# A change to a kernel

A Trainium2 kernel in raw Bass. Each change is traced through the code before it is run; then its result is given, and at the end why.

## The inputs

The reference program's inputs, by name, type and shape:

~~~text
L0_attn_x: float32 [2, 1024, 512]
L0_attn_Wq: float32 [512, 512]
L0_attn_bq: float32 [512]
L0_attn_Wk: float32 [512, 512]
L0_attn_bk: float32 [512]
L0_attn_Wv: float32 [512, 512]
L0_attn_bv: float32 [512]
L0_attn_Wo: float32 [512, 512]
L0_attn_bo: float32 [512]
L0_ffn_gate_w: float32 [1408, 512]
L0_ffn_up_w: float32 [1408, 512]
L0_ffn_down_w: float32 [512, 1408]
L0_ffn_gate_s: float32 [1408]
L0_ffn_up_s: float32 [1408]
L0_ffn_down_s: float32 [512]
~~~

## The kernel

This version passes the check below. Parts that the changes do not touch are left out, as marked.

~~~python
from contextlib import ExitStack
import concourse.bass as bass
from concourse import mybir
ALU = mybir.AluOpType
ACT = mybir.ActivationFunctionType
AX_X = mybir.AxisListType.X
F32 = mybir.dt.float32
F32R = mybir.dt.float32r
BF16 = mybir.dt.bfloat16
I32 = mybir.dt.int32
P = 128
NB, S, H = 2, 1024, 512
NH, D = 16, 32
INTER = 1408
KC = H // P
IT = INTER // P
CH = 512
CC = S // CH
TJ = CH // P
KT = S // P
HEADS = NB * NH
HALF = P // (D // 2)
VW = 2 * D
SCALE = float(1.0 / (D ** 0.5))
LN_EPS = 1e-5
NEG = -1e30
SHIFT = 55.0
SLOTS = 4
K_DOT = 3 * D
K_ALL = K_DOT + 3
HI_ROWS = ((0, 2), (0, 4))
LO_ROWS = (4, 2)
S_PIECES = []
# ... lines 34 to 41 left out
M_ENTRY = 4
M_AFTER = 2
LO_AT = 32
S_BANKS = [[piece] for piece in S_PIECES[:-2]] + [S_PIECES[-2:]]
S_BANKS.insert(M_ENTRY, [])
ST_PIECES = [(0, 0, 512, 0), (0, 512, 512, 512), (1, 128, 384, 128), (1, 512, 512, 512),
             (2, 256, 384, 256), (2, 640, 384, 640), (7, 768, 256, 896), (3, 384, 384, 384), (3, 768, 256, 768),
             (6, 768, 256, 768), (4, 512, 512, 512), (5, 640, 384, 640)]
NPC = len(ST_PIECES)
NS = NPC - 1
assert len(S_BANKS) == NPC
EARLY_QK = (0, 0, 1, 1, 1, 1, 1, 1)
EARLY_V = (2, 4, 5, 6)
EARLY = [(0, i) for i in range(NPC) if i != M_ENTRY] + [(1, i) for i in range(NPC)]
assert sum(EARLY_QK + EARLY_V) == len(EARLY)
def s_before(entry):
    return entry - (entry > M_ENTRY)
P_STRIDE = S + P
P_SIZE = KT // 2 * P_STRIDE
P_OFF = [kt * P_STRIDE if 2 * kt < KT else (KT - kt) * S for kt in range(KT)]
P_LOW = max(i for i, piece in enumerate(ST_PIECES) if 2 * piece[0] < KT)
PAIRS = HEADS // 2
GROUPS = HEADS // 4
PV_AFTER = ((3, 9), (3, 9))
TEST_AFTER = (4, 4)
PV_GROUPS = [
    (0, [[("vl", 0)], [("vl", 1)], [("vl", 2)], [("vl", 3)]]),
    (1, [[("v", 0), ("w", 4)], [("v", 1), ("l", None)], [("v", 2), ("l", 4)], [("v", 3), ("l", 5)], [("w", 5)]]),
    (2, [[("v", 0), ("w", 6)], [("v", 1), ("l", None)], [("v", 2), ("l", 4)]]),
    (2, [[("v", 3), ("l", 5)], [("v", 4), ("l", 6)], [("v", 5), ("l", 7)], [("w", 7)]]),
]
PV_TAIL = [
    PV_GROUPS[0],
    (1, [[("vl", kt)] for kt in range(6)]),
    (2, [[("vl", kt)] for kt in range(4)]),
    (2, [[("vl", kt)] for kt in range(4, 8)]),
]
assert len(PV_GROUPS) == len(PV_TAIL) == len(PV_AFTER[0]) + len(PV_AFTER[1])
PV_FIRST = {("vl", 0, 0), ("vl", 1, 0), ("vl", 2, 0), ("v", 1, 0), ("w", 1, 4), ("v", 2, 0), ("w", 2, 6)}
PV_LAST = {("vl", 0, 3), ("vl", 1, 5), ("vl", 2, 7), ("v", 1, 3), ("l", 1, 5), ("w", 1, 5), ("v", 2, 5), ("l", 2, 7), ("w", 2, 7)}
PARTS = 3
PART_DONE = (2, 4, 4)
QW = 256
def part_done(part, pairs):
    return PART_DONE[part] * pairs if part == 0 or pairs < PAIRS else PART_DONE[part] * (PAIRS - 1) + 2
SUM_KT = KT // 2
SUM_SLOTS = 3
FFN_COLS = KC * INTER
W_COLS = H // 2
WARM = 9
LATE_STATS = 4
FFN_PIECE = 3 * FFN_COLS // HEADS
assert IT * H == FFN_COLS
def transformer_block(nc, x, wq, wk, wv, wo, bqk, bv, bo, ffn, gs, us, ds, cos, sin, shift_rows, out):
    ctx = ExitStack()
    with ctx:
        def sb(name, shape, dt, scope=ctx):
            return scope.enter_context(nc.sbuf_tensor(name, shape, dt))
        def sem(name):
            return ctx.enter_context(nc.semaphore(name))
        scratch = nc.dram_tensor("qk_scratch", [2, HEADS, D // 2, 6, S], F32, kind="Internal").ap()
        shift_copy = nc.dram_tensor("shift_copy", [1 + K_ALL - K_DOT, SLOTS * S], F32, kind="Internal").ap()
        ffn_copy = nc.dram_tensor("ffn_copy", [P, 3 * FFN_COLS], F32, kind="Internal").ap()
        rec_rows = nc.dram_tensor("rec_rows", [GROUPS, 4, S], F32, kind="Internal").ap()
# ... lines 106 to 127 left out
            o_raw = sb("o_raw", [P, 2, S + 2 * QW], F32, under_xT)
# ... lines 129 to 132 left out
        sb("under_xT_rest", [P, 2 * KC * CH + 64], F32)
        with ExitStack() as under_wo_st:
            w_st = sb("w_st", [P, 2, KC, W_COLS], F32, under_wo_st)
        with ExitStack() as after_wo:
            xst_c = sb("xst_c", [P, TJ, H], F32, after_wo)
        p_sum = sb("p_sum", [P, SUM_SLOTS, S // 2], F32)
        o_w = [sb(f"o_w{k}", [P, S // 2], F32) for k in range(2)]
        bv_sb = o_w[1]
        with ExitStack() as after_v:
            oT_hi = sb("oT_hi", [P, KC, CH], F32R, after_v)
            oT_lo = sb("oT_lo", [P, KC, CH], F32R, after_v)
            xr = sb("xr", [P, CC, TJ, H], F32, after_v)
        with ExitStack() as stage_c2:
            silu = sb("silu", [P, 2, CH], F32, stage_c2)
# ... lines 147 to 150 left out
        v_sb = sb("v_sb", [P, NB, KT, H], F32)
# ... lines 152 to 168 left out
        v_slot = sb("v_slot", [P, SLOTS, KT, VW], F32)
# ... lines 170 to 193 left out
        o_T = sb("o_T", [P, GROUPS, S], F32)
        ps = ctx.enter_context(nc.psum_tensor("ps", [P, 8, 512], F32))
        T_BANK, MM_BANK, FLAG_BANK = 0, 4, 5
        S_BANK, ST_BANK, O_BANK = 0, 4, 7
        S_RING, ST_RING = 4, 3
        M_BANK = S_BANK + M_ENTRY % S_RING
# ... lines 200 to 225 left out
        rot_hi = sem("rot_hi")
        rot_lo = sem("rot_lo")
        scr_out = [sem(f"scr_out{k}") for k in range(2)]
        v_ps = sem("v_ps")
        v_ready = sem("v_ready")
        bv_in = sem("bv_in")
        v_biased = sem("v_biased")
        slot_ones = sem("slot_ones")
        v_copied = sem("v_copied")
        shift_copied = sem("shift_copied")
        q_rows = sem("q_rows")
        k_rows = sem("k_rows")
        row_max_init = sem("row_max_init")
# ... lines 239 to 247 left out
        exp_done = sem("exp_done")
        p_low_masked = sem("p_low_masked")
        p_high_masked = sem("p_high_masked")
        p_sum_step = sem("p_sum_step")
        p_summed = sem("p_summed")
        p_sum_read = sem("p_sum_read")
        pv_part = [sem(f"pv_part{k}") for k in range(PARTS)]
        o_evac = sem("o_evac")
        o_moved = [sem(f"o_moved{k}") for k in range(2)]
# ... lines 257 to 259 left out
        o_joined = sem("o_joined")
# ... lines 261 to 287 left out
        N_CH = NB * CC
        block = ctx.enter_context(nc.Block())
        def stage_a_done(eng):
            eng.wait_ge(v_ready, N_CH * TJ)
            eng.wait_ge(rope_done, 4 * N_CH)
            eng.wait_ge(rot_lo, 4 * N_CH)
            eng.wait_ge(v_ps, N_CH * TJ)
        def stage_c1_done(eng):
            eng.wait_ge(x2_ready, N_CH * TJ)
            eng.wait_ge(o_ps, N_CH * TJ)
        def chunks(eng):
            with eng.Fori(0, NB) as b:
                for cc in range(CC):
                    yield b, cc, b * CC + cc
        def xT_of(n):
            return (xU_hi, xU_lo) if n in (0, 2) else (xT_hi, xT_lo)
        def t_bank(j, n):
            if n < N_CH:
                return T_BANK + j
            return MM_BANK + j if n == N_CH else T_BANK + (j + 2) % TJ
        def o_bank(u, part):
            return (O_BANK, ST_BANK + 2, ST_BANK)[part] if u == PAIRS - 1 else O_BANK
        def rec_of(g):
            if g == GROUPS - 1:
                return rec_last[:, :]
            return o_T[:, GROUPS - 1, :] if g < GROUPS - 2 else k_st[:, (HEADS - 2) % SLOTS, :].bitcast(F32)
        def next_tiles(c, j):
            if c == 0:
                return range(TJ) if j == 2 else ()
            return (2 * j, 2 * j + 1) if j < 2 else ()
        def x2_tile(c, j):
            b, cc = divmod(c, CC)
            return (x2_0, x2_1)[b][:, cc * TJ + j, :]
        @block.sync
        def _(sp):
            def load_x(dst, c):
                b, cc = divmod(c, CC)
                return sp.dma_start(dst, x[b, cc * CH:(cc + 1) * CH, :].rearrange("(j p) h -> p j h", p=P))
# ... lines 326 to 341 left out
            def load_head(t, slot):
                for dst, src in ((q_st, scratch[0]), (k_st, scratch[1])):
                    sp.dma_start(dst[0:K_DOT, slot, :].bitcast(F32), src[t, :, :, :].rearrange("i r s -> (i r) s")).then_inc(head_in[slot], 16)
            sp.dma_start(shift_copy, shift_rows).then_inc(shift_copied, 16)
            def load_late():
                sp.wait_ge(w_lo_done, 4)
                sp.wait_ge(v_lo_done, 2)
                sp.dma_start(bv_sb[:, :], bv.partition_broadcast(P)).then_inc(bv_in, 16)
                sp.wait_ge(shift_copied, 16)
                sp.dma_start(k_st[K_DOT:K_ALL, :, :].rearrange("p t s -> p (t s)").bitcast(F32), shift_copy[1:, :]).then_inc(k_rows, 16)
            for c in range(N_CH):
                b, cc = divmod(c, CC)
                if c == N_CH - 1:
                    sp.wait_ge(v_ps, TJ * c)
                    for k in range(2):
                        sp.wait_ge(scr_out[k], 48 * 2 * CC)
                    for t in range(SLOTS):
                        load_head(t, t)
# ... lines 360 to 373 left out
            def load_max(u):
                sp.wait_ge(max_T, u + 1)
                slot = u % SLOTS
                for part, rows in enumerate((neg_hi_T, neg_lo_T)):
                    sp.dma_start(q_st[K_DOT + part:K_DOT + part + 1, slot, :].bitcast(F32), rows[:, u % 2, :].bitcast(F32)).then_inc(max_in[slot], 16)
            def move_pair(u, heads=range(2)):
                sp.wait_ge(o_evac, PARTS * (u + 1))
                if u == 2:
                    sp.wait_ge(v_biased, N_CH * TJ)
                if u % 2 == 0 and u >= 2:
                    sp.wait_ge(l_out, 16 * (u // 2))
                for a in heads:
                    t = 2 * u + a
                    rows = slice(t % 4 * D, (t % 4 + 1) * D)
                    v_rows, l_rows = slice(VW * a, VW * a + D), slice(VW * a + D, VW * (a + 1))
                    sp.dma_start(o_T[rows, t // 4, :], o_raw[v_rows, u % 2, 0:S]).then_inc(o_moved[u % 2], 16)
                    sp.dma_start(l_cols[:, t % 4, :], o_raw[VW * a + D:VW * a + D + 1, u % 2, 0:S].rearrange("o (p e) -> o p e", e=KT)).then_inc(o_moved[u % 2], 16)
                    sp.dma_start(o_w[t // 4 % 2][rows, :], o_raw[l_rows, u % 2, S:S + 2 * QW]).then_inc(o_moved[u % 2], 16)
            def move_last_pair():
                u = PAIRS - 1
                sp.wait_ge(o_evac, PARTS * PAIRS)
                for a in range(2):
                    row = VW * a + D
                    sp.dma_start(l_cols[:, 2 + a, :], o_raw[row:row + 1, u % 2, 0:S].rearrange("o (p e) -> o p e", e=KT)).then_inc(o_moved[u % 2], 16)
                for a in range(2):
                    sp.dma_start(o_T[(2 + a) * D:(3 + a) * D, GROUPS - 1, :], o_raw[VW * a:VW * a + D, u % 2, 0:S]).then_inc(o_moved[u % 2], 16)
            def store_rec(g):
                sp.wait_ge(l_rec, g + 1)
                sp.dma_start(rec_rows[g].rearrange("h (p e) -> p h e", e=KT), l_cols[:, :, :]).then_inc(l_out, 16)
            def load_rec(g):
                sp.wait_ge(l_out, 16 * (g + 1))
                if g > 0:
                    sp.wait_ge(o_scaled, g)
                if g == GROUPS - 2:
                    sp.wait_ge(st_ps, NPC * (HEADS - 1))
                for h in range(4):
                    sp.dma_start(rec_of(g)[h * D:(h + 1) * D, :], rec_rows[g, h].partition_broadcast(D)).then_inc(rec_in, 16)
            def b_step(t):
                if t % 2 == 0 and t >= 4:
                    move_pair((t - 4) // 2, (0,))
                if t + 1 < HEADS:
                    load_max(t + 1)
                if t % 2 == 0 and t >= 4:
                    move_pair((t - 4) // 2, (1,))
                if t % 4 == 3 and t >= 7:
                    store_rec((t - 7) // 4)
                if t == HEADS - 2:
                    sp.wait_ge(st_ps, NPC * t)
                    sp.dma_start(wo_st[:, :, :], wo).then_inc(wo_in, 16)
                cols = slice(t * FFN_PIECE, (t + 1) * FFN_PIECE)
                if t == 0:
                    stage_a_done(sp)
                else:
                    sp.wait_ge(flag_done, 2 * t)
                sp.dma_start(flag_st[:, :], ffn[:, cols]).then_inc(flag_in, 16)
                sp.dma_start(ffn_copy[:, cols], ffn[:, cols]).then_inc(ffn_copied, 16)
                if t == HEADS - 1:
                    sp.wait_ge(pv_part[2], part_done(2, PAIRS - 1))
                    sp.dma_start(bo_sb[:, :], bo.partition_broadcast(P)).then_inc(c_in, 16)
                    sp.dma_start(ds_sb[:, :], ds.partition_broadcast(P)).then_inc(c_in, 16)
                    sp.wait_ge(v_copied, HEADS)
                    load_x(xr[:, 0, :, :], 0).then_inc(xr_in[0], 16)
                if t % 4 == 3 and t >= 7:
                    load_rec((t - 7) // 4)
                if t + SLOTS == NH:
                    for k in range(2):
                        sp.wait_ge(scr_out[k], 48 * 2 * N_CH)
                if t + SLOTS < HEADS:
                    sp.wait_ge(st_ps, NPC * (t + 1))
                    load_head(t + SLOTS, t % SLOTS)
# ... lines 444 to 446 left out
            move_pair(PAIRS - 2)
            sp.wait_ge(pv_part[2], part_done(2, PAIRS))
            move_last_pair()
            store_rec(GROUPS - 1)
# ... lines 451 to 453 left out
            def load_ffn(m, dst, done):
                sp.dma_start(dst[:, :, :].rearrange("p a n -> p (a n)").bitcast(F32), ffn_copy[:, m * FFN_COLS:(m + 1) * FFN_COLS]).then_inc(done, 16)
            load_ffn(0, wg_sb, gate_in)
            for k in range(CC):
                sp.wait_ge(x2_ready, TJ * (k + 1))
                load_x(xr[:, k, :, :], CC + k).then_inc(xr_in[CC + k], 16)
            load_ffn(1, wu_sb, up_in)
            load_ffn(2, wd_sb, down_in)
# ... lines 462 to 468 left out
        def _(pool):
# ... lines 470 to 476 left out
                               pattern=[[-1, 512]], channel_multiplier=1).then_inc(consts, 1)
            pool.wait_ge(const_in, 80)
            def value_weight_lo(n):
                cols = slice(n % 2 * W_COLS, (n % 2 + 1) * W_COLS)
                pool.wait_ge(w_hi_done, n + 1)
                pool.tensor_tensor(w_lo[2][:, :, cols], w_st[:, n % 2, :, :], w_hi[2][:, :, cols].bitcast(F32), ALU.subtract).then_inc(v_lo_done, 1)
            def add_value_bias(n):
                b, kt = divmod(n, KT)
                if n == 0:
                    pool.wait_ge(bv_in, 16)
                pool.wait_ge(v_ready, n + 1)
                pool.tensor_tensor(v_sb[:, b, kt, :], v_sb[:, b, kt, :], bv_sb[:, :], ALU.add).then_inc(v_biased, 1)
            for c in range(N_CH):
                for p in range(4):
                    n = 4 * c + p
                    pool.wait_ge(eo_ready, n + 1)
                    if n >= 2:
                        pool.wait_ge(rot_lo, n - 1)
                    pool.tensor_tensor(rot[:, p % 2, 0, :], ecos[:, p % 2, :], osin[:, p % 2, :], ALU.subtract)
                    pool.tensor_tensor(rot[:, p % 2, 1, :], ocos[:, p % 2, :], esin[:, p % 2, :], ALU.add).then_inc(rope_done, 1)
                    if n < 2:
                        value_weight_lo(4 + n)
                    if c > 0:
                        add_value_bias(TJ * (c - 1) + p)
            pool.wait_ge(t_ps, TJ * N_CH)
            pool.memset(v_slot[:, :, :, D:VW], 1.0).then_inc(slot_ones, 1)
            pool.wait_ge(slot_ones, 1)
            def copy_v(t):
                b, h = divmod(t, NH)
                pool.wait_ge(v_biased, TJ * CC * (b + 1))
                if t >= SLOTS:
                    pool.wait_ge(pv_part[2], PART_DONE[2] * ((t - SLOTS) // 2 + 1))
                pool.tensor_copy(v_slot[:, t % SLOTS, :, 0:D], v_sb[:, b, :, h * D:(h + 1) * D]).then_inc(v_copied, 1)
            def scale_group(g):
                pool.wait_ge(rec_in, 64 * (g + 1))
                pool.tensor_tensor(o_T[:, g, S // 2:S], o_T[:, g, S // 2:S], o_w[g % 2][:, :], ALU.add).then_inc(o_joined, 1)
                pool.wait_ge(o_joined, g + 1)
                pool.tensor_tensor(o_T[:, g, :], o_T[:, g, :], rec_of(g), ALU.mult).then_inc(o_scaled, 1)
            def scale_last_group():
                g, half = GROUPS - 1, S // 2
                pool.wait_ge(rec_in, 64 * (g + 1))
                pool.tensor_tensor(o_T[:, g, 0:half], o_T[:, g, 0:half], rec_of(g)[:, 0:half], ALU.mult).then_inc(o_scaled, 1)
                pool.tensor_tensor(o_T[0:2 * D, g, half:S], o_T[0:2 * D, g, half:S], o_w[g % 2][0:2 * D, :], ALU.add).then_inc(o_joined, 1)
                pool.wait_ge(o_joined, g + 1)
                pool.tensor_tensor(o_T[:, g, half:S], o_T[:, g, half:S], rec_of(g)[:, half:S], ALU.mult).then_inc(o_scaled, 1)
            def mask_low(t):
                base = t % SLOTS * P_SIZE
                low = p32[:, base:base + P_SIZE].rearrange("p (j w) -> p j w", w=P_STRIDE)[:, :, 0:P]
                pool.wait_ge(exp_done, NPC * t + P_LOW + 1)
                pool.affine_select(out=low, in_=low, compare_op=ALU.is_ge, fill=0.0, base=0,
                                   pattern=[[0, KT // 2], [1, P]], channel_multiplier=-1).then_inc(p_low_masked, 1)
            def sum_p(t):
                def second_half(kt):
                    at = t % SLOTS * P_SIZE + P_OFF[kt] + S // 2 - P * kt
                    return p32[:, at:at + S // 2]
                total = p_sum[:, t % SUM_SLOTS, :]
                if t >= SUM_SLOTS:
                    pool.wait_ge(p_sum_read, 2 * ((t - SUM_SLOTS) // 2 + 1))
                pool.tensor_tensor(total, second_half(0), second_half(1), ALU.add).then_inc(p_sum_step, 1)
                pool.wait_ge(p_sum_step, 2 * t + 1)
                pool.tensor_tensor(total, total, second_half(2), ALU.add).then_inc(p_sum_step, 1)
                pool.wait_ge(p_sum_step, 2 * t + 2)
                pool.tensor_tensor(total, total, second_half(3), ALU.add).then_inc(p_summed, 1)
            def mask_high(t):
                base = t % SLOTS * P_SIZE
                high = p32[:, base + P:base + P + KT // 2 * S].rearrange("p (j w) -> p j w", w=S)[:, :, S - P:S]
                pool.wait_ge(exp_done, NPC * (t + 1))
                pool.affine_select(out=high, in_=high, compare_op=ALU.is_ge, fill=0.0, base=0,
                                   pattern=[[0, KT // 2], [1, P]], channel_multiplier=-1).then_inc(p_high_masked, 1)
            for t in range(HEADS):
                copy_v(t)
                if t % 4 == 0 and t >= 8:
                    scale_group((t - 8) // 4)
                mask_low(t)
                if t < HEADS - 2:
                    sum_p(t)
                mask_high(t)
                if t < TJ:
                    add_value_bias(TJ * (N_CH - 1) + t)
            def add_bias(c):
                pool.wait_ge(xr_in[c], 16)
                for j in range(TJ):
                    xt = xr[:, c % CC, j, :]
                    pool.tensor_tensor(xt, xt, bo_sb[:, :], ALU.add).then_inc(xr_ready, 1)
            pool.wait_ge(c_in, 32)
            add_bias(0)
# ... lines 563 to 568 left out
            for c in range(N_CH):
# ... lines 570 to 573 left out
                for j in range(0, TJ, 2):
                    pool.wait_ge(y_scaled, TJ * c + j + 1)
                    pool.tensor_tensor(y_sb[:, j, :], y_sb[:, j, :], x2_tile(c, j), ALU.add).then_inc(y_ready[j], 1)
        @block.scalar
        def _(act):
            def std_of(n):
                act.wait_ge(ln_moments, n + 2)
                act.wait_ge(ln_rstd, n + 1)
                act.activation(std[:, :], moments[:, TJ * n:TJ * (n + 1), 1], ACT.Sqrt, bias=eps[:, 0:1]).then_inc(ln_std, 1)
            def first_std(half):
                act.wait_ge(ln_moments, half + 1)
                act.activation(std[:, 2 * half:2 * half + 2], moments[:, 2 * half:2 * half + 2, 1], ACT.Sqrt, bias=eps[:, 0:1]).then_inc(ln_std, 1)
            def transposed_hi(n, j):
                act.wait_ge(t_ps, TJ * n + j + 1)
                act.copy(xT_of(n)[0][:, :, j * P:(j + 1) * P], ps[:, t_bank(j, n), :].rearrange("p (k t) -> p k t", t=P)).then_inc(t_hi, 1)
# ... lines 589 to 591 left out
            def weight_hi(n):
                m, cols = n // 2, slice(n % 2 * W_COLS, (n % 2 + 1) * W_COLS)
                act.wait_ge(w_in[n % 2], 16 * (n // 2 + 1))
                act.copy(w_hi[m][:, :, cols], w_st[:, n % 2, :, :]).then_inc(w_hi_done, 1)
            first_std(0)
            first_std(1)
# ... lines 598 to 604 left out
            for c in range(N_CH):
                b, cc = divmod(c, CC)
                def high(p):
                    n = 4 * c + p
                    act.wait_ge(rope_done, n + 1)
                    if n >= 2:
                        act.wait_ge(scr_out[p % 2], 48 * (n // 2))
                    act.copy(st_hi[:, p % 2, :, :].rearrange("p e s -> p (e s)"),
                             rot[:, p % 2, :, :].rearrange("p e s -> p (e s)")).then_inc(rot_hi, 1)
# ... lines 614 to 628 left out
                def max_high(u):
                    act.wait_ge(max_T_ps, u + 1)
                    act.activation(neg_hi_T[:, u % 2, :], ps[0:KT, M_BANK, 0:P], ACT.Copy, scale=-1.0).then_inc(max_hi, 1)
                def values(j):
                    act.wait_ge(v_ps, TJ * c + j + 1)
                    act.copy(v_sb[:, b, cc * TJ + j, :], ps[:, MM_BANK + j, :]).then_inc(v_ready, 1)
                if c + 1 < N_CH:
                    for j in range(TJ):
# ... lines 637 to 646 left out
            def exp_piece(t, i):
                kt, q0, w, keep = ST_PIECES[i]
                act.wait_ge(st_ps, NPC * t + i + 1)
                at = t % SLOTS * P_SIZE + P_OFF[kt] + keep - P * kt
                act.activation(p32[:, at:at + q0 + w - keep], ps[:, ST_BANK + i % ST_RING, keep - q0:w], ACT.Exp, scale=SCALE).then_inc(exp_done, 1)
            def evacuate(u, part):
                act.wait_ge(pv_part[part], part_done(part, u + 1))
                if u >= 2:
                    act.wait_ge(o_moved[u % 2], 96 * (u // 2))
                src = ps[:, o_bank(u, part), :]
                if part == 0:
                    act.copy(o_raw[:, u % 2, 0:S // 2], src).then_inc(o_evac, 1)
                elif u == PAIRS - 1:
                    act.copy(o_raw[:, u % 2, S // 2 + QW * (part - 1):S // 2 + QW * part], src[:, 0:QW]).then_inc(o_evac, 1)
                else:
                    dst = o_raw[:, u % 2, S // 2:S + 2 * QW].rearrange("p (s q c) -> p s q c", s=2, c=QW)
                    act.copy(dst[:, :, part - 1, :], src.rearrange("p (s c) -> p s c", c=QW)).then_inc(o_evac, 1)
            def next_max(t):
                if t >= 1:
                    act.wait_ge(max_in[(t - 1) % SLOTS], 32 * ((t - 1) // SLOTS + 1))
                max_high(t + 1)
            def b_step(t):
                if t >= SLOTS:
                    act.wait_ge(pv_part[2], PART_DONE[2] * ((t - SLOTS) // 2 + 1))
                for i in range(NPC):
                    exp_piece(t, i)
                    if i == M_AFTER and t + 1 < HEADS:
                        next_max(t)
                    if t % 2 == 0 and t >= 2 and i == PV_AFTER[0][0]:
                        evacuate((t - 2) // 2, 0)
                    if t % 2 == 0 and t >= 2 and i == PV_AFTER[0][1]:
                        evacuate((t - 2) // 2, 1)
                    if t % 2 == 1 and t >= 3 and i == PV_AFTER[1][1]:
                        evacuate((t - 3) // 2, 2)
# ... lines 681 to 684 left out
            def output_weight_hi(half):
                rows = slice(half * KC // 2, (half + 1) * KC // 2)
                act.copy(wo_hi[:, rows, :], wo_st[:, rows, :]).then_inc(wo_hi_done, 1)
            act.wait_ge(wo_in, 16)
            act.wait_ge(st_ps, NPC * HEADS)
            output_weight_hi(0)
            def o_hi(c, j):
                b, cc = divmod(c, CC)
                cols = slice(cc * CH + j * P, cc * CH + (j + 1) * P)
                act.copy(oT_hi[:, :, j * P:(j + 1) * P], o_T[:, b * KC:(b + 1) * KC, cols]).then_inc(o_hi_done, 1)
            evacuate(PAIRS - 1, 0)
            output_weight_hi(1)
# ... lines 697 to 731 left out
        def _(dve):
            def ln_first(n, tiles):
                for j in range(TJ):
                    ins = dve.bn_stats(stats[:, j, :], tiles[j])
                ins.then_inc(ln_stats, 1)
                ln_moments_of(n)
            def ln_moments_of(n):
                dve.wait_ge(ln_stats, n + 2)
                for j in range(TJ):
                    ins = dve.bn_aggr(moments[:, TJ * n + j, :], stats[:, j, :])
                ins.then_inc(ln_moments, 1)
            def ln_reciprocal(n):
                dve.wait_ge(ln_std, n + 2)
                dve.reciprocal(rstd[:, TJ * n:TJ * (n + 1)], std[:, :]).then_inc(ln_rstd, 1)
            def normalize(n, j, dst, tile):
                return dve.tensor_scalar(dst, tile, moments[:, TJ * n + j, 0:1], rstd[:, TJ * n + j:TJ * n + j + 1], ALU.subtract, ALU.mult)
            def ln_second(n):
                ln_reciprocal(n)
                dve.wait_ge(ln_rstd, n + 2)
                for j in range(TJ):
                    ins = normalize(n, j, xn[:, j, :], x_st[:, j, :])
                ins.then_inc(ln_done, 1)
            def first_stats(half):
                for j in (2 * half, 2 * half + 1):
                    dve.wait_ge(x_tile[j], 16)
                    ins = dve.bn_stats(stats[:, j, :], x_st[:, j, :])
                ins.then_inc(ln_stats, 1)
                dve.wait_ge(ln_stats, half + 1)
                for j in (2 * half, 2 * half + 1):
                    ins = dve.bn_aggr(moments[:, j, :], stats[:, j, :])
                ins.then_inc(ln_moments, 1)
            def first_tokens(half):
                pair = slice(2 * half, 2 * half + 2)
                dve.wait_ge(ln_std, half + 1)
                dve.reciprocal(rstd[:, pair], std[:, pair]).then_inc(ln_rstd, 1)
                dve.wait_ge(ln_rstd, half + 1)
                for j in (2 * half, 2 * half + 1):
                    ins = normalize(0, j, xn[:, j, :], x_st[:, j, :])
                ins.then_inc(ln_done, 1)
            def transposed_lo(n, j):
                tile = slice(j * P, (j + 1) * P)
                hi, lo = xT_of(n)
                dve.wait_ge(t_hi, TJ * n + j + 1)
                dve.tensor_tensor(lo[:, :, tile], ps[:, t_bank(j, n), :].rearrange("p (k t) -> p k t", t=P),
                                  hi[:, :, tile].bitcast(F32), ALU.subtract).then_inc(t_lo, 1)
            x_tiles = [x_st[:, j, :] for j in range(TJ)]
            def weight_lo(n):
                m, cols = n // 2, slice(n % 2 * W_COLS, (n % 2 + 1) * W_COLS)
                dve.wait_ge(w_hi_done, n + 1)
                dve.tensor_tensor(w_lo[m][:, :, cols], w_st[:, n % 2, :, :], w_hi[m][:, :, cols].bitcast(F32), ALU.subtract).then_inc(w_lo_done, 1)
# ... lines 782 to 797 left out
            def whole_max(u):
                dve.wait_ge(s_max, NS * (u + 1))
                if u > 0:
                    dve.wait_ge(max_T_ps, u)
                dve.tensor_reduce(max8[:, :], row_max[:, u % 2, :, :], AX_X, ALU.max).then_inc(max_ready, 1)
            def max_low(u):
                dve.wait_ge(max_hi, u + 1)
                dve.scalar_tensor_tensor(out=neg_lo_T[:, u % 2, :], in0=ps[0:KT, M_BANK, 0:P], scalar=-1.0,
                                         in1=neg_hi_T[:, u % 2, :].bitcast(F32), op0=ALU.mult, op1=ALU.subtract).then_inc(max_T, 1)
            def early(first, last):
                for u, i in EARLY[first:last]:
                    max_piece(u, i)
                    if u == 1 and i == 0:
                        whole_max(0)
                    if u == 1 and i == M_ENTRY:
                        max_low(0)
# ... lines 814 to 828 left out
                def rotate(p):
                    n = 4 * c + p
                    dve.wait_ge(qk_ps, n + 1)
                    if n >= 2:
                        dve.wait_ge(rope_done, n - 1)
                    for bank, dst, trig, bias in ((0, ecos, cos_sb, 0), (0, esin, sin_sb, 0), (1, osin, sin_sb, 1), (1, ocos, cos_sb, 1)):
                        ins = dve.scalar_tensor_tensor(out=dst[:, p % 2, :], in0=ps[:, MM_BANK + 2 * (p % 2) + bank, :],
                                                       scalar=bqk_sb[:, 2 * p + bias:2 * p + bias + 1], in1=trig[:, pos], op0=ALU.add, op1=ALU.mult)
                    ins.then_inc(eo_ready, 1)
                def low(p):
                    n = 4 * c + p
                    dve.wait_ge(rot_hi, n + 1)
                    if n >= 2:
                        dve.wait_ge(scr_out[p % 2], 48 * (n // 2))
                    dve.tensor_tensor(st_lo[:, p % 2, :, :].rearrange("p e s -> p (e s)"), rot[:, p % 2, :, :].rearrange("p e s -> p (e s)"),
                                      st_hi[:, p % 2, :, :].rearrange("p e s -> p (e s)").bitcast(F32), ALU.subtract).then_inc(rot_lo, 1)
                def next_statistics():
                    dve.wait_ge(x_in, 16 * (c + 1))
                    ln_first(c + 1, x_tiles)
                def next_tokens():
                    dve.wait_ge(t_ps, TJ * (c + 1))
                    ln_second(c + 1)
# ... lines 851 to 883 left out
            def test_weights(t):
                dve.wait_ge(flag_in, 16 * (t + 1))
                for half in range(2):
                    if t == 0 and half == 0:
                        dve.wait_ge(flag_init, 1)
                    else:
                        dve.wait_ge(flag_done, 2 * t + half)
                    cols = slice(half * FFN_PIECE // 2, (half + 1) * FFN_PIECE // 2)
                    dve.scalar_tensor_tensor(out=flag_bits[:, :], in0=flag_st[:, cols].bitcast(I32), scalar=(1 << 12) - 1,
                                             in1=flag_bits[:, :], op0=ALU.bitwise_and, op1=ALU.bitwise_or).then_inc(flag_done, 1)
            def reciprocals(g):
                for k in range(2):
                    dve.wait_ge(o_moved[k], 96 * (g + 1) - (32 if (g, k) == (GROUPS - 1, 1) else 0))
                dve.reciprocal(l_cols[:, :, :], l_cols[:, :, :]).then_inc(l_rec, 1)
            def b_step(t):
                for i in range(NPC):
                    if t + 2 < HEADS:
                        max_piece(t + 2, i)
                    if t < HEADS - 1 and i == 0:
                        whole_max(t + 1)
                    if t < HEADS - 1 and i == M_ENTRY:
                        max_low(t + 1)
                    if t > 0 and i == TEST_AFTER[t % 2]:
                        test_weights(t - 1)
                    if t % 4 == 3 and t >= 7 and i == 2:
                        reciprocals((t - 7) // 4)
# ... lines 910 to 914 left out
            for half in range(2):
                rows = slice(half * KC // 2, (half + 1) * KC // 2)
                dve.wait_ge(wo_hi_done, half + 1)
                dve.tensor_tensor(wo_lo[:, rows, :], wo_st[:, rows, :], wo_hi[:, rows, :].bitcast(F32), ALU.subtract).then_inc(wo_lo_done, 1)
            def o_lo(c, j):
                b, cc = divmod(c, CC)
                cols = slice(cc * CH + j * P, cc * CH + (j + 1) * P)
                tile = slice(j * P, (j + 1) * P)
                dve.wait_ge(o_hi_done, TJ * c + j + 1)
                dve.tensor_tensor(oT_lo[:, :, tile], o_T[:, b * KC:(b + 1) * KC, cols], oT_hi[:, :, tile].bitcast(F32), ALU.subtract).then_inc(o_lo_done, 1)
            for j in range(TJ):
                o_lo(0, j)
            reciprocals(GROUPS - 1)
            def token_tile(c, j):
                if c > 0:
                    dve.wait_ge(t_ps, TJ * (N_CH + c - 1) + j + 1)
                normalize(N_CH + c, j, xst_c[:, j, :], x2_tile(c, j)).then_inc(x2_tokens, 1)
            def tokens(c):
                dve.wait_ge(ln_rstd, N_CH + c + 2)
                for j in range(TJ):
                    token_tile(c, j)
            def residual(c, j):
                dve.wait_ge(o_ps, TJ * c + j + 1)
                dve.wait_ge(xr_ready, TJ * c + j + 1)
                if (c, j) == (1, 0):
                    dve.wait_ge(o_scaled, GROUPS - 1)
                dve.tensor_tensor(x2_tile(c, j), ps[:, j, :], xr[:, c % CC, j, :], ALU.add).then_inc(x2_ready, 1)
            def tile_stats(c, j):
                dve.wait_ge(x2_ready, TJ * c + j + 1)
                return dve.bn_stats(stats[:, j, :], x2_tile(c, j))
            def chunk_moments(c):
                tile_stats(c, TJ - 1).then_inc(ln_stats, 1)
                ln_moments_of(N_CH + c)
# ... lines 948 to 991 left out
                def scale(j):
                    if j < TJ - 1:
                        dve.wait_ge(y_ps, (TJ - 1) * c + j + 1)
                    else:
                        dve.wait_ge(down_ps, IT * (c + 1))
                    dve.wait_ge(y_out[j], 16 * c)
                    dve.tensor_tensor(y_sb[:, j, :], ps[:, MM_BANK + j, :], ds_sb[:, :], ALU.mult).then_inc(y_scaled, 1)
                def add_x2(j):
                    dve.wait_ge(y_scaled, TJ * c + j + 1)
                    dve.tensor_tensor(y_sb[:, j, :], y_sb[:, j, :], x2_tile(c, j), ALU.add).then_inc(y_ready[j], 1)
# ... lines 1002 to 1008 left out
        def _(pe):
            def transpose_tile(n, j, tokens):
                for kc in range(KC):
                    ins = pe.transpose(ps[:, t_bank(j, n), kc * P:(kc + 1) * P], tokens[:, kc * P:(kc + 1) * P], ident[:, :])
                ins.then_inc(t_ps, 1)
            def product(dst, terms, low=None):
                for k, (w, m) in enumerate(terms):
                    if low is not None and k == 2 * KC:
                        pe.wait_ge(t_lo, low)
                    ins = pe.matmul(dst, w, m, start=(k == 0), stop=(k == len(terms) - 1))
                return ins
            THREE_O = ((0, oT_hi), (1, oT_hi), (0, oT_lo))
# ... lines 1021 to 1041 left out
            def transpose_max(v):
                pe.wait_ge(max_ready, v + 1)
                if v + 1 < HEADS:
                    pe.wait_ge(s_max, NS * (v + 1) + s_before(M_ENTRY - S_RING) + 1)
                if v > 0:
                    pe.wait_ge(max_T, v)
                pe.transpose(ps[0:KT, M_BANK, 0:P], max8[:, :], ident[:, :]).then_inc(max_T_ps, 1)
            def early(first, last):
                for u, i in EARLY[first:last]:
                    if i == M_ENTRY:
                        transpose_max(0)
                    else:
                        score_bank(u, i)
# ... lines 1055 to 1069 left out
            def a_chunk(c):
# ... lines 1071 to 1075 left out
                for p in range(4):
# ... lines 1077 to 1080 left out
                    if p < 2 and c > 0:
                        pe.wait_ge(v_ready, TJ * c - 2 + 2 * p)
                    elif p >= 2:
                        pe.wait_ge(eo_ready, 4 * c + p - 1)
# ... lines 1085 to 1114 left out
            def shifted_piece(t, i):
                kt, q0, w, keep = ST_PIECES[i]
                slot = t % SLOTS
                if i == 0:
                    pe.wait_ge(max_in[slot], 32 * (t // SLOTS + 1))
                if t > 0 or i >= ST_RING:
                    pe.wait_ge(exp_done, NPC * t + i - ST_RING + 1)
                pe.matmul(ps[:, ST_BANK + i % ST_RING, 0:w], k_st[0:K_ALL, slot, kt * P:(kt + 1) * P], q_st[0:K_ALL, slot, q0:q0 + w],
                          start=True, stop=True).then_inc(st_ps, 1)
            def output_product(u, a, part, kind, kt):
                slot, bank = (2 * u + a) % SLOTS, o_bank(u, part)
                q_end = S // 2 if part == 0 else S // 2 + QW * part
# ... lines 1127 to 1143 left out
                                start=((kind, part, kt) in PV_FIRST), stop=((kind, part, kt) in PV_LAST), skip_group_check=True)
                if kt is None and part == 2:
                    ins.then_inc(p_sum_read, 1)
                if (kind, part, kt) in PV_LAST and kind != "l":
                    ins.then_inc(pv_part[part], 1)
            def output_products(u, group):
                part, rounds = (PV_TAIL if u == PAIRS - 1 else PV_GROUPS)[group]
                if group == 0:
                    pe.wait_ge(exp_done, NPC * (2 * u + 1) + P_LOW + 1)
                    pe.wait_ge(v_copied, 2 * u + 2)
                    pe.wait_ge(p_low_masked, 2 * u + 2)
                elif group == 1:
                    if u < PAIRS - 1:
                        pe.wait_ge(p_summed, 2 * u + 2)
                    pe.wait_ge(p_high_masked, 2 * u + 2)
                if group < PARTS and u == PAIRS - 1 and part > 0:
                    pe.wait_ge(exp_done, NPC * HEADS)
                elif group < PARTS and PARTS * u + part > 0:
                    pe.wait_ge(o_evac, PARTS * u + part)
                for products in rounds:
                    for a in range(2):
                        for kind, kt in products:
                            output_product(u, a, part, kind, kt)
            def b_step(t):
                for i in range(NPC):
                    if i != M_ENTRY and t + 2 < HEADS:
                        score_bank(t + 2, i)
                    if t < HEADS:
                        shifted_piece(t, i)
                    if i == M_ENTRY - 1 and t < HEADS - 1:
                        transpose_max(t + 1)
                    if t >= 2 and i in PV_AFTER[t % 2]:
                        output_products(t // 2 - 1, t % 2 * len(PV_AFTER[0]) + PV_AFTER[t % 2].index(i))
            pe.wait_ge(q_rows, 16)
            pe.wait_ge(k_rows, 16)
            pe.wait_ge(v_ready, N_CH * TJ)
            for t in range(HEADS + 2):
                b_step(t)
            pe.wait_ge(wo_lo_done, 2)
            for c in range(N_CH):
                for j in range(TJ):
# ... lines 1185 to 1188 left out
                    if c + 1 == N_CH:
                        if j == 0:
                            pe.wait_ge(o_evac, PARTS * PAIRS)
                            pe.wait_ge(flag_ready, 1)
                        pe.wait_ge(x2_tokens, j + 1)
# ... lines 1194 to 1203 left out
            def ffn_products(dt):
                def t(ap):
                    return ap if dt == F32R else ap.bitcast(F32)
                pe.wait_ge(gate_in, 16)
                pe.wait_ge(up_in, 16)
                def gate_up(c, i):
                    n = IT * c + i
                    if i >= 2:
                        pe.wait_ge(hid_ready, n - 1)
                    cols = slice(i * P, (i + 1) * P)
                    for k, (w, done) in enumerate(((wg_sb, g_ps), (wu_sb, u_ps))):
                        product(ps[:, T_BANK + 2 * (i % 2) + k, :],
                                [(t(w[:, kc, cols]), t(xT[:, kc, :])) for kc in range(KC) for xT in (xT_hi, xT_lo)]).then_inc(done, 1)
                def down(c, i, first):
                    if i == 0 and first:
# ... lines 1219 to 1261 left out
def kernel(L0_attn_x, L0_attn_Wq, L0_attn_bq, L0_attn_Wk, L0_attn_bk, L0_attn_Wv, L0_attn_bv, L0_attn_Wo, L0_attn_bo,
# ... lines 1263 to 1266 left out
    def rows_on_partitions(w):
        return np.ascontiguousarray(np.asarray(w).reshape(-1, P, w.shape[1]).transpose(1, 0, 2).reshape(P, -1))
    order = np.arange(H).reshape(2, HALF, D // 2, 2).transpose(0, 3, 1, 2).reshape(-1)
    def per_partition(v, n):
        return np.ascontiguousarray(np.asarray(v).reshape(n, P).T)
# ... lines 1272 to 1274 left out
    arrays = {
# ... lines 1276 to 1282 left out
        "cos": np.tile(np.cos(freqs).astype(np.float32), (HALF, 1)), "sin": np.tile(np.sin(freqs).astype(np.float32), (HALF, 1)),
# ... lines 1284 to 1286 left out
    aps = {k: nc.dram_tensor(f"in_{k}", v.shape, mybir.dt.from_np(v.dtype), kind="ExternalInput").ap() for k, v in arrays.items()}
    out = nc.dram_tensor("out", (NB, S, H), F32, kind="ExternalOutput").ap()
# ... lines 1289 to 1292 left out
~~~

## The check

Each version is built for the chip and then run in the instruction-level simulator with its race detector on. The run must end, and the outputs must be finite and agree with the reference within bounds. A version can fail by a data race, a semaphore race, a deadlock, NaN or inf, wrong values, a read of memory that it has not written, or a refusal by the build. The simulator fills memory that was never written with NaN and refuses most reads of bytes that still belong to an earlier tile.

## Change 1, to the kernel above

~~~diff
--- before.py
+++ after.py
@@ -70,20 +70,23 @@
     (2, [[("v", 0), ("w", 6)], [("v", 1), ("l", None)], [("v", 2), ("l", 4)]]),
     (2, [[("v", 3), ("l", 5)], [("v", 4), ("l", 6)], [("v", 5), ("l", 7)], [("w", 7)]]),
 ]
-PV_TAIL = [
+PLAIN = (0, PAIRS - 1)
+PV_PLAIN = [
     PV_GROUPS[0],
     (1, [[("vl", kt)] for kt in range(6)]),
     (2, [[("vl", kt)] for kt in range(4)]),
     (2, [[("vl", kt)] for kt in range(4, 8)]),
 ]
-assert len(PV_GROUPS) == len(PV_TAIL) == len(PV_AFTER[0]) + len(PV_AFTER[1])
+assert len(PV_GROUPS) == len(PV_PLAIN) == len(PV_AFTER[0]) + len(PV_AFTER[1])
 PV_FIRST = {("vl", 0, 0), ("vl", 1, 0), ("vl", 2, 0), ("v", 1, 0), ("w", 1, 4), ("v", 2, 0), ("w", 2, 6)}
 PV_LAST = {("vl", 0, 3), ("vl", 1, 5), ("vl", 2, 7), ("v", 1, 3), ("l", 1, 5), ("w", 1, 5), ("v", 2, 5), ("l", 2, 7), ("w", 2, 7)}
 PARTS = 3
 PART_DONE = (2, 4, 4)
 QW = 256
 def part_done(part, pairs):
-    return PART_DONE[part] * pairs if part == 0 or pairs < PAIRS else PART_DONE[part] * (PAIRS - 1) + 2
+    return sum(2 if u in PLAIN else PART_DONE[part] for u in range(pairs))
+def moved(k, pairs):
+    return sum(64 if 2 * n + k in PLAIN else 96 for n in range(pairs))
 SUM_KT = KT // 2
 SUM_SLOTS = 3
 FFN_COLS = KC * INTER
@@ -136,8 +139,8 @@
         with ExitStack() as after_wo:
             xst_c = sb("xst_c", [P, TJ, H], F32, after_wo)
         p_sum = sb("p_sum", [P, SUM_SLOTS, S // 2], F32)
-        o_w = [sb(f"o_w{k}", [P, S // 2], F32) for k in range(2)]
-        bv_sb = o_w[1]
+        o_w = sb("o_w", [P, S // 2], F32)
+        bv_sb = sb("bv_sb", [P, H], F32)
         with ExitStack() as after_v:
             oT_hi = sb("oT_hi", [P, KC, CH], F32R, after_v)
             oT_lo = sb("oT_lo", [P, KC, CH], F32R, after_v)
@@ -229,7 +232,6 @@
         v_ps = sem("v_ps")
         v_ready = sem("v_ready")
         bv_in = sem("bv_in")
-        v_biased = sem("v_biased")
         slot_ones = sem("slot_ones")
         v_copied = sem("v_copied")
         shift_copied = sem("shift_copied")
@@ -378,17 +380,17 @@
                     sp.dma_start(q_st[K_DOT + part:K_DOT + part + 1, slot, :].bitcast(F32), rows[:, u % 2, :].bitcast(F32)).then_inc(max_in[slot], 16)
             def move_pair(u, heads=range(2)):
                 sp.wait_ge(o_evac, PARTS * (u + 1))
-                if u == 2:
-                    sp.wait_ge(v_biased, N_CH * TJ)
                 if u % 2 == 0 and u >= 2:
                     sp.wait_ge(l_out, 16 * (u // 2))
+                    sp.wait_ge(o_joined, u // 2)
                 for a in heads:
                     t = 2 * u + a
                     rows = slice(t % 4 * D, (t % 4 + 1) * D)
                     v_rows, l_rows = slice(VW * a, VW * a + D), slice(VW * a + D, VW * (a + 1))
                     sp.dma_start(o_T[rows, t // 4, :], o_raw[v_rows, u % 2, 0:S]).then_inc(o_moved[u % 2], 16)
                     sp.dma_start(l_cols[:, t % 4, :], o_raw[VW * a + D:VW * a + D + 1, u % 2, 0:S].rearrange("o (p e) -> o p e", e=KT)).then_inc(o_moved[u % 2], 16)
-                    sp.dma_start(o_w[t // 4 % 2][rows, :], o_raw[l_rows, u % 2, S:S + 2 * QW]).then_inc(o_moved[u % 2], 16)
+                    if u not in PLAIN:
+                        sp.dma_start(o_w[rows, :], o_raw[l_rows, u % 2, S:S + 2 * QW]).then_inc(o_moved[u % 2], 16)
             def move_last_pair():
                 u = PAIRS - 1
                 sp.wait_ge(o_evac, PARTS * PAIRS)
@@ -480,12 +482,6 @@
                 cols = slice(n % 2 * W_COLS, (n % 2 + 1) * W_COLS)
                 pool.wait_ge(w_hi_done, n + 1)
                 pool.tensor_tensor(w_lo[2][:, :, cols], w_st[:, n % 2, :, :], w_hi[2][:, :, cols].bitcast(F32), ALU.subtract).then_inc(v_lo_done, 1)
-            def add_value_bias(n):
-                b, kt = divmod(n, KT)
-                if n == 0:
-                    pool.wait_ge(bv_in, 16)
-                pool.wait_ge(v_ready, n + 1)
-                pool.tensor_tensor(v_sb[:, b, kt, :], v_sb[:, b, kt, :], bv_sb[:, :], ALU.add).then_inc(v_biased, 1)
             for c in range(N_CH):
                 for p in range(4):
                     n = 4 * c + p
@@ -496,27 +492,37 @@
                     pool.tensor_tensor(rot[:, p % 2, 1, :], ocos[:, p % 2, :], esin[:, p % 2, :], ALU.add).then_inc(rope_done, 1)
                     if n < 2:
                         value_weight_lo(4 + n)
-                    if c > 0:
-                        add_value_bias(TJ * (c - 1) + p)
             pool.wait_ge(t_ps, TJ * N_CH)
             pool.memset(v_slot[:, :, :, D:VW], 1.0).then_inc(slot_ones, 1)
             pool.wait_ge(slot_ones, 1)
             def copy_v(t):
                 b, h = divmod(t, NH)
-                pool.wait_ge(v_biased, TJ * CC * (b + 1))
+                pool.wait_ge(v_ready, TJ * CC * (b + 1))
                 if t >= SLOTS:
-                    pool.wait_ge(pv_part[2], PART_DONE[2] * ((t - SLOTS) // 2 + 1))
-                pool.tensor_copy(v_slot[:, t % SLOTS, :, 0:D], v_sb[:, b, :, h * D:(h + 1) * D]).then_inc(v_copied, 1)
+                    pool.wait_ge(pv_part[2], part_done(2, (t - SLOTS) // 2 + 1))
+                if t == 0:
+                    pool.wait_ge(bv_in, 16)
+                cols = slice(h * D, (h + 1) * D)
+                pool.tensor_tensor(v_slot[:, t % SLOTS, :, 0:D], v_sb[:, b, :, cols], bv_sb[:, cols].unsqueeze(1).to_broadcast([P, KT, D]),
+                                   ALU.add).then_inc(v_copied, 1)
+            def join_group(g):
+                for k in range(2):
+                    pool.wait_ge(o_moved[k], moved(k, g + 1))
+                rows = slice(2 * D if g == 0 else 0, 4 * D)
+                if g == 0:
+                    pool.wait_ge(p_low_masked, 8)
+                pool.tensor_tensor(o_T[rows, g, S // 2:S], o_T[rows, g, S // 2:S], o_w[rows, :], ALU.add).then_inc(o_joined, 1)
+                if g == 0:
+                    pool.wait_ge(o_joined, 1)
             def scale_group(g):
                 pool.wait_ge(rec_in, 64 * (g + 1))
-                pool.tensor_tensor(o_T[:, g, S // 2:S], o_T[:, g, S // 2:S], o_w[g % 2][:, :], ALU.add).then_inc(o_joined, 1)
                 pool.wait_ge(o_joined, g + 1)
                 pool.tensor_tensor(o_T[:, g, :], o_T[:, g, :], rec_of(g), ALU.mult).then_inc(o_scaled, 1)
             def scale_last_group():
                 g, half = GROUPS - 1, S // 2
                 pool.wait_ge(rec_in, 64 * (g + 1))
                 pool.tensor_tensor(o_T[:, g, 0:half], o_T[:, g, 0:half], rec_of(g)[:, 0:half], ALU.mult).then_inc(o_scaled, 1)
-                pool.tensor_tensor(o_T[0:2 * D, g, half:S], o_T[0:2 * D, g, half:S], o_w[g % 2][0:2 * D, :], ALU.add).then_inc(o_joined, 1)
+                pool.tensor_tensor(o_T[0:2 * D, g, half:S], o_T[0:2 * D, g, half:S], o_w[0:2 * D, :], ALU.add).then_inc(o_joined, 1)
                 pool.wait_ge(o_joined, g + 1)
                 pool.tensor_tensor(o_T[:, g, half:S], o_T[:, g, half:S], rec_of(g)[:, half:S], ALU.mult).then_inc(o_scaled, 1)
             def mask_low(t):
@@ -530,12 +536,12 @@
                     at = t % SLOTS * P_SIZE + P_OFF[kt] + S // 2 - P * kt
                     return p32[:, at:at + S // 2]
                 total = p_sum[:, t % SUM_SLOTS, :]
-                if t >= SUM_SLOTS:
-                    pool.wait_ge(p_sum_read, 2 * ((t - SUM_SLOTS) // 2 + 1))
+                if t >= SUM_SLOTS + 2:
+                    pool.wait_ge(p_sum_read, 2 * ((t - 2 - SUM_SLOTS) // 2 + 1))
                 pool.tensor_tensor(total, second_half(0), second_half(1), ALU.add).then_inc(p_sum_step, 1)
-                pool.wait_ge(p_sum_step, 2 * t + 1)
+                pool.wait_ge(p_sum_step, 2 * t - 3)
                 pool.tensor_tensor(total, total, second_half(2), ALU.add).then_inc(p_sum_step, 1)
-                pool.wait_ge(p_sum_step, 2 * t + 2)
+                pool.wait_ge(p_sum_step, 2 * t - 2)
                 pool.tensor_tensor(total, total, second_half(3), ALU.add).then_inc(p_summed, 1)
             def mask_high(t):
                 base = t % SLOTS * P_SIZE
@@ -548,11 +554,11 @@
                 if t % 4 == 0 and t >= 8:
                     scale_group((t - 8) // 4)
                 mask_low(t)
-                if t < HEADS - 2:
+                if t % 4 == 3 and t >= 7:
+                    join_group((t - 7) // 4)
+                if t // 2 not in PLAIN:
                     sum_p(t)
                 mask_high(t)
-                if t < TJ:
-                    add_value_bias(TJ * (N_CH - 1) + t)
             def add_bias(c):
                 pool.wait_ge(xr_in[c], 16)
                 for j in range(TJ):
@@ -652,11 +658,11 @@
             def evacuate(u, part):
                 act.wait_ge(pv_part[part], part_done(part, u + 1))
                 if u >= 2:
-                    act.wait_ge(o_moved[u % 2], 96 * (u // 2))
+                    act.wait_ge(o_moved[u % 2], moved(u % 2, u // 2))
                 src = ps[:, o_bank(u, part), :]
                 if part == 0:
                     act.copy(o_raw[:, u % 2, 0:S // 2], src).then_inc(o_evac, 1)
-                elif u == PAIRS - 1:
+                elif u in PLAIN:
                     act.copy(o_raw[:, u % 2, S // 2 + QW * (part - 1):S // 2 + QW * part], src[:, 0:QW]).then_inc(o_evac, 1)
                 else:
                     dst = o_raw[:, u % 2, S // 2:S + 2 * QW].rearrange("p (s q c) -> p s q c", s=2, c=QW)
@@ -667,7 +673,7 @@
                 max_high(t + 1)
             def b_step(t):
                 if t >= SLOTS:
-                    act.wait_ge(pv_part[2], PART_DONE[2] * ((t - SLOTS) // 2 + 1))
+                    act.wait_ge(pv_part[2], part_done(2, (t - SLOTS) // 2 + 1))
                 for i in range(NPC):
                     exp_piece(t, i)
                     if i == M_AFTER and t + 1 < HEADS:
@@ -893,7 +899,7 @@
                                              in1=flag_bits[:, :], op0=ALU.bitwise_and, op1=ALU.bitwise_or).then_inc(flag_done, 1)
             def reciprocals(g):
                 for k in range(2):
-                    dve.wait_ge(o_moved[k], 96 * (g + 1) - (32 if (g, k) == (GROUPS - 1, 1) else 0))
+                    dve.wait_ge(o_moved[k], moved(k, g + 1))
                 dve.reciprocal(l_cols[:, :, :], l_cols[:, :, :]).then_inc(l_rec, 1)
             def b_step(t):
                 for i in range(NPC):
@@ -1147,14 +1153,14 @@
                 if (kind, part, kt) in PV_LAST and kind != "l":
                     ins.then_inc(pv_part[part], 1)
             def output_products(u, group):
-                part, rounds = (PV_TAIL if u == PAIRS - 1 else PV_GROUPS)[group]
+                part, rounds = (PV_PLAIN if u in PLAIN else PV_GROUPS)[group]
                 if group == 0:
                     pe.wait_ge(exp_done, NPC * (2 * u + 1) + P_LOW + 1)
                     pe.wait_ge(v_copied, 2 * u + 2)
                     pe.wait_ge(p_low_masked, 2 * u + 2)
                 elif group == 1:
-                    if u < PAIRS - 1:
-                        pe.wait_ge(p_summed, 2 * u + 2)
+                    if u not in PLAIN:
+                        pe.wait_ge(p_summed, 2 * u)
                     pe.wait_ge(p_high_masked, 2 * u + 2)
                 if group < PARTS and u == PAIRS - 1 and part > 0:
                     pe.wait_ge(exp_done, NPC * HEADS)
~~~

### Trace

**Step 1. The diff in order.**
- `PLAIN = (0, PAIRS - 1)`; `PV_TAIL` becomes `PV_PLAIN`, now also used by pair 0. `part_done` is rewritten and `moved` is new.
- `o_w` becomes one [128, 512] buffer. `bv_sb` gets its own [128, 512] buffer.
- Semaphore `v_biased`, `add_value_bias` and its calls go.
- `move_pair` drops the `v_biased` wait, adds `o_joined`, and skips the `o_w` DMA for plain pairs.
- `copy_v` now adds the bias through a broadcast operand.
- `join_group` is split out of `scale_group`; `scale_last_group` reads the single `o_w`.
- `sum_p` is skipped for plain pairs; its `p_sum_read` and `p_sum_step` counts shift.
- `evacuate`, the `b_step` of ACT, `reciprocals` and `output_products` take the new counts.

**Step 2. `part_done`.** HEADS is 32 and PAIRS is 16. A plain pair increments at `("vl",1,5)` and `("vl",2,7)`, once per head, so 2. A normal part 1 counts `("v",1,3)` and `("w",1,5)` for two heads, so 4; `"l"` is excluded by `kind != "l"`. Part 2 at pairs = 1, 2, 15, 16 gives 2, 6, 58, 60. `copy_v(4)` waits 2, `copy_v(6)` waits 6, and SP at t = 31 waits 58. The last increment of a normal pair is `("w",7)` with a = 1, the final product of group 3; a plain pair ends on `("vl",7)`. Matmuls complete in program order according to the Trainium skill's TensorE page, so a full count covers the earlier reads of that slot.

**Step 3. Pair 0 in one bank.** `o_bank(0, part)` is bank 7 for every part, while the last pair uses three banks. Could part 1's start clear or overwrite part 0 too early? Group 1 waits `o_evac` 1 and group 2 waits 2, through `PARTS * u + part`. Group 3 continues part 2. ACT evacuates at t = 2 (i = 3 and 9) and t = 3 (i = 9), in step with PE. Columns 512 onward of `o_raw[:, 0, ...]` beyond S stay unwritten for pair 0, but its `move_pair` reads only 0:S. The body of `output_product` is partly left out; its `vl` form already serves the last pair and the hunk leaves it alone.

**Step 4. Masks and exponentials for pair 0.** Group 1 reads kt 0 to 5, group 3 reads up to 7. Group 1 waits `p_high_masked` 2, and `mask_high(1)` itself waits `exp_done` 24. All pieces of both heads are therefore ready without `p_summed`.

**Step 5. `sum_p` counts.** It runs for t = 2 to 29. At t = 2 the first add makes `p_sum_step` 1 and the wait is 2·2−3 = 1; the next makes 2 and the wait is 2. At t = 29, 54 steps precede; the waits are 55 and 56. `p_summed` is t−1 after head t, so pair 1 needs 2 and pair 14 needs 28, which is `2 * u`. Slots: heads 2, 3, 4 take slots 2, 0, 1 unused. Head 5 reuses head 2's slot and waits `p_sum_read` 2 (pair 1); head 7 waits 4 (pair 2). Part 2 of each pair that is not plain issues two increments, and part 1's read is earlier on PE. Pool at t = 5 waits for PE's t = 5, i = 3 group, whose inputs are heads 2 and 3; no cycle.

**Step 6. `moved`.** For k = 0 the first pair gives 64, then 96 each. For k = 1 seven pairs give 672, then `move_last_pair` gives four DMAs, 64. `evacuate(2, ...)` waits 64, `evacuate(3, ...)` waits 96. Can a later pair's DMAs fill these counts? Pair 2g+2 waits `l_out` 16(g+1), which follows `reciprocals(g)`, and now `o_joined` g+1, which follows the Pool wait. Odd pairs follow on the same SP queue behind those waits. No foreign increment can meet them.

**Step 7. `join_group`.** It runs at Pool t = 7, 11, …, 31 for g = 0 to 6. At t = 7 it needs pairs 0 and 1, moved in SP `b_step(4)` and `b_step(6)`. SP's `move_pair(2)` in `b_step(8)` waits `o_joined` 1. Is there a cycle through `load_max(9)`, issued behind it? Pool at t = 7 needs only `exp_done` of head 7 up to `P_LOW`, whose maximum was loaded in `b_step(6)`. No cycle. At t = 31 it needs pair 13, moved in `b_step(30)`; `move_pair(14)` comes after the SP loop and waits 7.
For g = 0 only rows 64:128 are added, exactly those pair 1 writes in `o_w`, so no unwritten byte is read. `p_low_masked` 8 is reached by `mask_low(7)` just before.
`scale_group(g)` runs at t = 8 + 4g, after its join.

**Step 8. Single `o_w`.** Group g+1's first write follows `o_joined` g+1. `scale_last_group` reads rows 0:64 from pair 14, ordered by `rec_in` 512 through `reciprocals(7)`.

**Step 9. Does `o_w` alias something?** With `with` blocks freeing their space, `w_st` (8192 bytes), `xst_c` (8192) and then `p_sum` (6144) appear to start at one address. `o_w` would then occupy 6144 to 8192, under `xst_c[:, 3, :]`; the former `o_w[1]`, read for the last group, lay beyond it. Can `token_tile(0, 3)` on DVE write before `scale_last_group` reads? Of `o_scaled`, `residual(1, 0)` waits only 7, not the last group's 8 or 9. If DVE issues `tokens(0)` after `residual(2, 0)`, that residual's wait for `xr_ready` 9 orders it, provided Pool calls `scale_last_group` before `add_bias(2)`. PE uses the tokens only in `c + 1 == N_CH`, which suits the late placement. The DVE sequence (948 to 991) and where Pool calls `scale_last_group` (563 to 568) are left out. This stays open, with no printed fault.

**Step 10. `copy_v` and bias.** All three operands are SBUF and [128, 8, 32]; the bias view repeats along a free dimension with step 0, and dim 0 stays partitions. `bv_in` is waited at t = 0, `v_ready` 8 or 16 covers the batch. The old in-place waits are covered by these. `bv_sb` keeps the byte range of the former `o_w[1]` and nothing moves into it, so the `v_biased` wait in `move_pair` has no remaining purpose. `xr` reuse still waits `v_copied` 32. Space is unchanged.

**Step 11. Weighing.** All counts agree on first, middle and last trips, and no certain failure appears. The riskiest new access is the last group's read of `o_w`, whose producer is closed by `pool.wait_ge(rec_in, 64 * (g + 1))`; its later reuse under `xst_c` is the remaining possible race. The forecast is a pass.

Verdict before the run: it passes the check (chance of passing: 69 in 100).

### Result

The version passed the check. It also gave the right result on a Trainium2 chip.

## Why change 1 passed

A near version failed with a data race:

~~~text
RaceCondition: Serialization hazard (Pool instruction with Q7 core 4 reading SBUF partitions 64-79 then Pool instruction with Q7 core 0 reading SBUF partitions 64-79): the earlier instruction is Pool instruction #83 and engine Pool is only synchronized with Pool instructions through #79 when the current instruction issues; two Q7 cores both reading, or both writing, the same 16 SBUF partitions at the same time can corrupt data and hang the Pool engine (seen on trn2 hardware). Make the Pool engine wait for the earlier instruction's completion before it issues the current one.
Earlier instruction:
[cut]
~~~

From that version to this one:

~~~diff
--- before.py
+++ after.py
@@ -510,5 +510,9 @@
                     pool.wait_ge(o_moved[k], moved(k, g + 1))
                 rows = slice(2 * D if g == 0 else 0, 4 * D)
+                if g == 0:
+                    pool.wait_ge(p_low_masked, 8)
                 pool.tensor_tensor(o_T[rows, g, S // 2:S], o_T[rows, g, S // 2:S], o_w[rows, :], ALU.add).then_inc(o_joined, 1)
+                if g == 0:
+                    pool.wait_ge(o_joined, 1)
             def scale_group(g):
                 pool.wait_ge(rec_in, 64 * (g + 1))
~~~

The narrowest place is `join_group(0)`. Its rows are `slice(2 * D if g == 0 else 0, 4 * D)`, so partitions 64 to 127. Every other printed Pool call near it starts at partition 0.

Q7 cores count from the operand's start partition. Core 0 therefore handles 64-79 in this add, while core 4 handles them in `mask_low(7)` before it and `sum_p(7)` after it. The Trainium skill's GPSIMD page says consecutive Pool instructions are no barrier between cores. The deciding rule, that two cores may not both read or both write the same 16 partitions at once, comes from the message.

The near version lacks the two `if g == 0` waits. Its message names core 4 reading 64-79, then core 0 reading them, with Pool synchronized only through #79 while the earlier instruction is #83. The message names neither in code terms, but the printed lines fit: only the group-0 add has core 0 on 64-79 among the printed Pool calls. Pool's last wait on itself before it, `p_sum_step` 10 in `sum_p(6)`, covers the second add of head 6. If that is #79, the third add, `mask_high(6)`, `copy_v(7)` and `mask_low(7)` are #80 to #83.

`pool.wait_ge(p_low_masked, 8)` waits for `mask_low(7)`, the eighth mask. `pool.wait_ge(o_joined, 1)` finishes the add before `sum_p(7)`. Removing only one of them: not run. Later groups start at 0, so their cores match their neighbours'.

The trace in hindsight. The forecast was right, but no step saw the core mapping. Step 7 decided the ordering of `join_group`, yet treated `p_low_masked` 8 only as a count that is "reached" and skipped `pool.wait_ge(o_joined, 1)`.

False steps:
- Step 3, "Columns 512 onward": columns 512 to 1023 are written; the unwritten ones start at 1024.
- Step 7, "needs only `exp_done`": `copy_v(7)` also waits `pv_part[2]` at 6.
- Step 7, "runs at t = 8 + 4g": this holds for g = 0 to 5; for g = 6 it gives t = 32, past the loop `for t in range(HEADS)`.
- Step 11, "The riskiest new access is the last group's read of `o_w`": it is the start-64 add.

Step 9 guessed the addresses and rested on left-out DVE and Pool lines; the simulator reported no race there, and the chip result was right. Step 3 leaned on the part-hidden `output_product`.

To carry over. When a change adds a Pool instruction whose operands start at a partition other than 0, map its Q7 cores from that start and check that Pool waits for completion both before and after it, against neighbours touching the same partitions from another start.
